# A change to a kernel

A Trainium2 kernel in raw Bass. Each change is traced through the code before it is run; then its result is given, and at the end why.

## The inputs

From the reference program:

~~~python
kernel_name = 'mk_flamingo_gated_d2_seqx_r4_1784e0'
~~~

The reference program's inputs, by name, type and shape:

~~~text
x: float32 [4, 512, 512]
itok_BxS_13_99985: int32 [4, 512]
ctx_2048: float32 [4, 512, 512]
g_xattn: float32 [2]
g_ffn: float32 [2]
L0_ffn_w_gate: float32 [2048, 512]
L0_ffn_w_up: float32 [2048, 512]
L0_ffn_w_down: float32 [512, 2048]
L1_xattn_gamma: float32 []
L1_ffn_gate_w: float32 [512, 64]
L1_ffn_bias: float32 [64]
L1_ffn_w_gate: float32 [64, 512, 192]
L1_ffn_w_up: float32 [64, 512, 192]
L1_ffn_w_down: float32 [64, 192, 512]
L1_ffn_ws_gate: float32 [512, 192]
L1_ffn_ws_up: float32 [512, 192]
L1_ffn_ws_down: float32 [192, 512]
~~~

## The kernel

This version passes the check below. Parts that the changes do not touch are left out, as marked.

~~~python
from contextlib import ExitStack, contextmanager
import numpy as np
import concourse.bass as bass
from concourse import mybir
F32 = mybir.dt.float32
BF16 = mybir.dt.bfloat16
FP8 = mybir.dt.float8e4
F32R = mybir.dt.float32r
I32 = mybir.dt.int32
I16 = mybir.dt.int16
ALU = mybir.AluOpType
ACT = mybir.ActivationFunctionType
AX = mybir.AxisListType
P = 128
D = 512
B, S = 4, 512
T = B * S
NT = T // P
KD = D // P
# ... lines 20 to 34 left out
HEADS = 8
DH = D // HEADS
# ... lines 37 to 41 left out
FR = F1 - P
ARENA_COLS = 14 * 1024
ROWS = T + CAP
RW = D + E1
def need(eng, sem, value):
    if isinstance(value, int) and value <= 0:
        return
    eng.wait_ge(sem, value)
def stand(eng):
    eng.nop(nofuse=True)
class Steps:
    def __init__(self, eng, sem, done=0):
        self.eng, self.sem, self.fixed = eng, sem, done
        self.turn, self.per = None, 0
    def link(self, ins, plain=False):
        ins.then_inc(self.sem, 1)
        self.fixed += 1
        self.eng.wait_ge(self.sem, self.fixed if self.turn is None else self.turn * self.per + self.fixed)
        if plain:
            stand(self.eng)
        return ins
    @contextmanager
    def loop(self, count, per):
        start = self.fixed
        with self.eng.Fori(0, count) as turn:
            self.turn, self.per = turn, per
            yield turn
            self.turn = None
        assert self.fixed - start == per, (self.fixed - start, per)
        self.fixed = start + count * per
def build(nc, x, ids, ctx, g_xattn, g_ffn, w_gate, w_up, w_down, gamma, gate_w, bias,
          ew_gate, ew_up, ew_down, sw_gate, sw_up, sw_down, out):
    x_v = x.rearrange("b (r p) d -> p (b r) d", p=P)
    ctx_v = ctx.rearrange("b (r p) d -> p (b r) d", p=P)
# ... lines 76 to 79 left out
    with ExitStack() as st:
        def sb(name, shape, dt=F32):
            return st.enter_context(nc.sbuf_tensor(name, shape, dt))
        def sem(name):
            return st.enter_context(nc.semaphore(name))
        chains = {}
        def steps(eng, name):
            if name not in chains:
                chains[name] = Steps(eng, sem(f"{name}_steps"))
            chains[name].eng = eng
            return chains[name]
        X = sb("X", [P, NT, D])
        CT = sb("CT", [P, B, KD, S])
        SLAB = sb("SLAB", [P, 48 * 256])
        XNT = sb("XNT", [P, KD, T])
        ident = sb("ident", [P, P])
# ... lines 96 to 100 left out
        tgate = sb("tgate", [P, 8])
        gam = sb("gam", [P, 1])
        stats = sb("stats", [P, NT, 6])
        mv = sb("mv", [P, NT, 2])
        rstd = sb("rstd", [P, NT])
# ... lines 106 to 108 left out
        place = ExitStack()
        whole = [place.enter_context(nc.sbuf_tensor("ARENA", [P, ARENA_COLS], F32))]
        used = [0]
        def arena(cols, dt=F32):
            a = whole[0][:, used[0]:used[0] + cols]
            used[0] += cols
            assert used[0] <= whole[0].shape[1], used[0]
            return a if dt is F32 else a.bitcast(dt)
# ... lines 117 to 120 left out
        def bank(n, m=1):
            return PS[:, 512 * n:512 * (n + m)]
# ... lines 123 to 150 left out
        with nc.Block() as block:
            @block.sync
            def _(sp):
                sp.dma_start(idi[0:NT, :], ids_v).then_inc(ids_in, 16)
                sp.dma_start(gates[:, 0:2], g_xattn.rearrange("(a n) -> a n", a=1).to_broadcast([P, 2])).then_inc(g_in, 16)
                sp.dma_start(gates[:, 2:4], g_ffn.rearrange("(a n) -> a n", a=1).to_broadcast([P, 2])).then_inc(g_in, 16)
                sp.dma_start(gam[:, :], gamma.rearrange("(a n) -> a n", a=1).to_broadcast([P, 1])).then_inc(g_in, 16)
                for g in range(4):
                    sp.dma_start(X[:, 4 * g:4 * g + 4, :], x_v[:, 4 * g:4 * g + 4, :]).then_inc(x_in[g], 16)
                for r in range(4):
                    sp.dma_start(cbuf[:, r, :], ctx_v[:, r, :]).then_inc(c_in[r], 16)
                with sp.Fori(1, B) as b:
                    for r in range(4):
                        sp.wait_ge(c_turned, b * 4 + (r - 3))
                        sp.dma_start(cbuf[:, r, :], ctx_v[:, bass.ds(b * 4 + r, 1), :]
                                     .rearrange("p a d -> p (a d)")).then_inc(c_in[r], 16)
            @block.gpsimd
            def _(pool):
# ... lines 169 to 183 left out
                def deviations(g):
# ... lines 185 to 187 left out
                    pool.tensor_tensor(rstd[:, four], rstd[:, four], neg_half[:, 0:1].to_broadcast([P, 4]), ALU.pow).then_inc(rstd_ready, 1)
# ... lines 189 to 207 left out
            def _(dve):
# ... lines 209 to 258 left out
                def normal_four(g):
                    dve.wait_ge(rstd_ready, g + 1)
                    for i in range(4 * g, 4 * g + 4):
                        need(dve, scattered[i % 8], 16 * (i // 8))
                        dve.tensor_scalar(hbuf[:, i % 8, :], X[:, i, :], mv[:, i, 0:1], rstd[:, i:i + 1],
                                          ALU.subtract, ALU.mult).then_inc(h_ready, 1)
# ... lines 265 to 284 left out
            def _(pe):
                pe.wait_ge(made, 1)
                pe.wait_ge(idf_ready, 1)
                pe.transpose(bank(0)[:, 0:NT], idf[0:NT, :], ident[0:NT, 0:NT]).then_inc(id_turned, 1)
# ... lines 289 to 305 left out
            def _(act):
                own = steps(act, "act")
                act.wait_ge(g_in, 48)
                own.link(act.activation(tgate[:, 0:4], gates[:, :], ACT.Tanh))
                own.link(act.activation(tgate[:, 4:5], tgate[:, 1:2], ACT.Copy, scale=gam[:, 0:1]))
                own.link(act.activation(tgate[:, 5:6], tgate[:, 2:3], ACT.Copy, scale=float(4 ** A_SHIFT)))
                with act.Fori(0, B) as b:
                    for r in range(4):
                        act.wait_ge(c_turned, b * 4 + (r + 1))
                        act.activation(CT[:, bass.ds(b, 1), :, r * P:(r + 1) * P].rearrange("p a k s -> p (a k) s"),
                                       bank(4 + r % 2).rearrange("p (k s) -> p k s", k=KD), ACT.Copy).then_inc(ct_out, 1)
# ... lines 317 to 353 left out
        def one(v, i):
            if isinstance(i, int):
                return v[:, i, :]
            return v[:, bass.ds(i, 1), :].rearrange("p a d -> p (a d)")
        def live(i, shift, low=0, high=NT):
            return not isinstance(i, int) or low <= i + shift < high
        def walk(eng, step, first, pairs, last):
            for j in range(first):
                step(j, j % 2)
            with eng.Fori(0, pairs) as turn:
                for par in range(2):
                    step(turn * 2 + (first + par), par)
            for j in range(first + 2 * pairs, last):
                step(j, j % 2)
        with nc.Block() as block:
            @block.sync
            def _(sp):
                def load_h(j, r):
                    sp.dma_start(hin[:, r, :], one(slot_in_v, j)).then_inc(h_in[r], 16)
                def load_w(n, par, c=None, r=None):
                    need(sp, wy_ready, n - 1)
                    sp.dma_start(wraw[:, par, 0:D], one(w_gate_v, n)).then_inc(w_in[par], 16)
                    sp.dma_start(wraw[:, par, D:2 * D], one(w_up_v, n)).then_inc(w_in[par], 16)
                    src = w_down_v[:, n // 4, n % 4, :] if c is None else \
                        w_down_v[:, bass.ds(c, 1), r, :].rearrange("p a d -> p (a d)")
                    sp.dma_start(wraw[:, par, 2 * D:3 * D], src).then_inc(w_in[par], 16)
                def store_y(j, par):
                    sp.wait_ge(y_out, j + 1)
                    sp.dma_start(one(slot_out_v, j), ysb[:, par, :]).then_inc(y_stored[par], 16)
# ... lines 383 to 417 left out
            def _(pe):
# ... lines 419 to 458 left out
                def step(j, par, r, count=None):
                    e_now, e_next = expert(j), expert(j + 1)
                    if not isinstance(j, int):
                        pe.wait_ge(h_in[r], count)
                    turn_h(j + 1, r)
                    turn_a(j, par)
                    z(j + 1, 1 - par, e_next)
                    y(j, par, e_now)
                    if not isinstance(j, int) or j < NT:
                        turn_w(j)
# ... lines 469 to 479 left out
            def _(act):
                def ht(j, par):
                    act.wait_ge(h_turned, j + 1)
                    need(act, z_done, j - 1)
                    act.activation(hT[:, par, :], bank(0), ACT.Copy).then_inc(ht_out, 1)
# ... lines 485 to 488 left out
                def at(j, par):
                    act.wait_ge(a_turned, j + 1)
                    need(act, y_done, j - 1)
                    act.activation(aT[:, par, :], bank(1), ACT.Copy).then_inc(at_out, 1)
                def y(j, par):
                    act.wait_ge(y_done, j + 1)
                    act.activation(ysb[:, par, :], bank(4 + par), ACT.Copy).then_inc(y_out, 1)
                def weights(n, c, r):
                    act.wait_ge(wq_turned, n + 1)
                    src = bank(6, 2).bitcast(BF16).rearrange("p (m k s) -> p m k s", m=4, k=KD)
                    cols = bass.ds(n * P, P) if not isinstance(n, int) else slice(n * P, n * P + P)
                    act.activation(WGT[:, :, cols], src[:, 0], ACT.Copy)
                    act.activation(WUT[:, :, cols], src[:, 1], ACT.Copy)
                    part = bass.ds(c * 4, 4) if not isinstance(c, int) else slice(4 * c, 4 * c + 4)
                    act.activation(WDT[:, part, r * P:(r + 1) * P], src[:, 2], ACT.Copy).then_inc(wq_out, 1)
                def step(j, q, turn=None):
                    par = q % 2
                    if live(j, 1, high=SLOTS):
                        ht(j + 1, 1 - par)
                    at(j, par)
                    if turn is not None:
                        weights(j - 1, turn if q else turn - 1, (q + 3) % 4)
                    elif 0 < j <= NT:
                        weights(j - 1, (j - 1) // 4, (j - 1) % 4)
                    if live(j, 1, high=SLOTS):
                        silu(j + 1, 1 - par)
                    if turn is None:
                        need(act, y_stored[par], 16 * (j // 2))
                    else:
                        act.wait_ge(y_stored[par], turn * 32 + 16 * (q // 2))
                    y(j, par)
# ... lines 520 to 529 left out
            def _(dve):
# ... lines 531 to 535 left out
                def scales(n, r, count=None):
# ... lines 537 to 540 left out
                    dve.tensor_scalar(winv[:, r, :].bitcast(I16), wm[:, r, :].bitcast(I16), -1.0, float(254 << 7),
                                      ALU.mult, ALU.add).then_inc(winv_ready, 1)
# ... lines 543 to 557 left out
                def step(j, q, count=None):
                    if live(j, 2):
                        scales(j + 2, (q + 2) % 4, count)
                    if live(j, 1):
                        sizes(j + 1, (q + 1) % 4)
                    if live(j, 0):
                        rounded_back(j, q % 4)
                    if live(j, 1, high=SLOTS):
                        product(j + 1, (q + 1) % 2)
# ... lines 567 to 578 left out
            def _(pool):
                def normal(n, r):
                    par = r % 2
                    pool.wait_ge(winv_ready, n + 1)
                    need(pool, wu_ready, n - 1)
                    stand(pool)
                    pool.tensor_tensor(blocks(wy[:, par, :]), blocks(wraw[:, par, :]), spread(winv[:, r, :]), ALU.mult).then_inc(wy_ready, 1)
                def push(n, par):
# ... lines 587 to 589 left out
                    pool.tensor_tensor(wu[:, par, :], ws[:, par, :], wy[:, par, :], ALU.add).then_inc(wu_ready, 1)
                def step(j, q):
                    if live(j, 2):
                        normal(j + 2, (q + 2) % 4)
                    if live(j, 1):
                        push(j + 1, (q + 1) % 2)
# ... lines 596 to 632 left out
        def part(a, i):
            return a[:, i:i + 1] if isinstance(i, int) else a[:, bass.ds(i, 1)]
        def flat(a, i, c):
            return a[:, i, c:c + 1] if isinstance(i, int) else a[:, bass.ds(i, 1), c:c + 1].rearrange("p a d -> p (a d)")
# ... lines 637 to 641 left out
        with nc.Block() as block:
            @block.gpsimd
            def _(pool):
# ... lines 645 to 670 left out
                def gather_four(g):
                    for i in range(4 * g, 4 * g + 4):
                        if g:
                            pool.wait_ge(yg_in[i % 4], 16 * g)
                        pool.indirect_dma_start(yg[:, i, :], None, slot_out,
                                                bass.IndirectOffsetOnAxis(ap=slot[:, i:i + 1], axis=0)).then_inc(yg_in[i % 4], 16)
# ... lines 677 to 682 left out
                def step(i, par):
                    if live(i, -1):
                        back_i(i - 1, 1, 1 - par)
                    if live(i, 1):
                        back_h(i + 1, 1 - par)
                    if live(i, 2):
                        deviation(i + 2, par)
                    if live(i, 0):
                        normal_i(i, 0, par)
                    if live(i, 2):
                        normal_h(i + 2)
                    if live(i, 0):
                        back_i(i, 0, par)
                        normal_i(i, 1, par)
# ... lines 697 to 706 left out
            def _(dve):
                own = steps(dve, "dve")
                def enter(i, r, count):
# ... lines 710 to 712 left out
                    own.link(dve.scalar_tensor_tensor(out=one(X, i), in0=one(yg, i), scalar=tgate[:, 0:1], in1=one(X, i),
                                                      op0=ALU.mult, op1=ALU.add), plain=True)
                    own.link(dve.bn_stats(st1[:, par, :], one(X, i)), plain=True)
                    dve.bn_aggr(mv1[:, par, :], st1[:, par, :]).then_inc(x1_ready, 1)
                def measure_h(i, par):
# ... lines 718 to 720 left out
                    own.link(dve.tensor_scalar(hn, one(X, i), mv1[:, par, 0:1], rs1[:, par:par + 1], ALU.subtract, ALU.mult))
                    own.link(dve.tensor_reduce(hmax, blocks(hn), AX.X, ALU.max, apply_absolute_value=True))
                    own.link(dve.tensor_scalar(hm[:, par, :].bitcast(I32), hmax.bitcast(I32), EXP_MASK, None, ALU.bitwise_and))
                    dve.tensor_scalar(hinv.bitcast(I32), hm[:, par, :].bitcast(I32), -1.0, MX_INV, ALU.mult, ALU.add).then_inc(hinv_ready, 1)
                def cast_h(i):
                    dve.wait_ge(hy_ready, i + 1)
                    need(dve, qh_ready, i)
                    stand(dve)
# ... lines 729 to 735 left out
                def measure_i(i, h, par):
# ... lines 737 to 739 left out
                    own.link(dve.tensor_reduce(imax, blocks(inter[:, par, h, :]), AX.X, ALU.max, apply_absolute_value=True))
                    own.link(dve.tensor_scalar(im[:, par, h, :].bitcast(I32), imax.bitcast(I32), EXP_MASK, None, ALU.bitwise_and))
                    dve.tensor_scalar(iinv[:, h, :].bitcast(I32), im[:, par, h, :].bitcast(I32), -1.0, MX_INV,
                                      ALU.mult, ALU.add).then_inc(iinv_ready, 1)
                def cast_i(i, h):
                    dve.wait_ge(iy_ready, i * 2 + (h + 1))
                    need(dve, iq_ready, i * 2 + (h - 1))
                    stand(dve)
                    dve.tensor_scalar(ic[:, h, :], iy[:, h, :], A_TOP, -A_TOP, ALU.min, ALU.max, saturate=False).then_inc(ic_ready, 1)
                def leave(i):
                    dve.wait_ge(down_done, i + 1)
                    own.link(dve.scalar_tensor_tensor(out=one(X, i), in0=bank(7), scalar=tgate[:, 5:6], in1=one(X, i),
                                                      op0=ALU.mult, op1=ALU.add), plain=True)
                    dve.bn_stats(one(stats, i), one(X, i)).then_inc(x2_ready, 1)
# ... lines 754 to 757 left out
                def step(i, par, r=None, count=None):
# ... lines 759 to 763 left out
                    if live(i, -2):
                        leave(i - 2)
# ... lines 766 to 780 left out
                with own.loop((NT - 4) // 4, 4 * 10) as turn:
# ... lines 782 to 785 left out
            @block.tensor
            def _(pe):
# ... lines 788 to 816 left out
                def step(i, par):
                    if live(i, 0):
                        gate_up(i, 0, par)
                        gate_up(i, 1, par)
                    if live(i, -1):
                        turn_i(i - 1, 0, 1 - par)
                    if live(i, 0):
                        gate_up(i, 2, par)
                        gate_up(i, 3, par)
                    if live(i, -1):
                        turn_i(i - 1, 1, 1 - par)
                    if live(i, 1):
                        turn_h(i + 1, 1 - par)
                    if live(i, -1):
                        down(i - 1)
                turn_h(0, 0)
                walk(pe, step, 2, (NT - 4) // 2, NT + 1)
            @block.scalar
            def _(act):
                def qt(i, par):
                    act.wait_ge(qh_turned, i + 1)
                    need(act, gu_done, i * 4 - 4)
                    act.activation(QT[:, par, :], bank(4).bitcast(BF16)[:, 0:D], ACT.Copy).then_inc(qt_out, 1)
                def silu(i, c):
                    act.wait_ge(gu_done, i * 4 + (c + 1))
                    need(act, inter_ready, i * 4 + (c - 1))
                    act.activation(gsil[:, c % 2, :], bank(c % 2), ACT.Silu, scale=float(2 ** A_SHIFT)).then_inc(gsil_ready, 1)
                def it(i, h):
                    act.wait_ge(it_turned, i * 2 + (h + 1))
                    need(act, down_done, i)
                    act.activation(IT[:, HI * h:HI * (h + 1)], bank(5 + h).bitcast(BF16), ACT.Copy).then_inc(it_out, 1)
                def step(i, par):
                    if live(i, 0):
                        silu(i, 0)
                        silu(i, 1)
                    if live(i, -1):
                        it(i - 1, 0)
                    if live(i, 0):
                        silu(i, 2)
                        silu(i, 3)
                    if live(i, 1):
                        qt(i + 1, 1 - par)
                    if live(i, -1):
# ... lines 860 to 892 stand in the diff
        ewd = [s[:, 2 * KD * F1:EW].rearrange("p (m d) -> p m d", m=2) for s in slabs]
        ew_gate_v = ew_gate.rearrange("e (p k) f -> p e (k f)", p=P)
        ew_up_v = ew_up.rearrange("e (p k) f -> p e (k f)", p=P)
        ew_down_v = ew_down.rearrange("e f d -> f e d")
        def hidden_product(pe, places, gate_up, part, rhs):
            for k in range(KD):
                for n in ((0,), (0, 1), (1,))[part]:
                    cols, dst = (slice(P, F1), places[part][n * FR:(n + 1) * FR]) if part == 1 else (slice(0, P), places[part])
                    last = pe.matmul(dst, gate_up[:, n, k, cols], rhs(k), start=(k == 0), stop=(k == KD - 1))
            return last
        def load_expert(sp, e, r):
            sp.dma_start(slabs[r][:, 0:KD * F1], one(ew_gate_v, e)).then_inc(ew_in[r], 16)
            sp.dma_start(slabs[r][:, KD * F1:2 * KD * F1], one(ew_up_v, e)).then_inc(ew_in[r], 16)
            sp.dma_start(ewd[r][:, 0, :], one(ew_down_v[0:P], e)).then_inc(ew_in[r], 16)
            sp.dma_start(ewd[r][0:FR, 1, :], one(ew_down_v[P:F1], e)).then_inc(ew_in[r], 16)
# ... lines 908 to 925 stand in the diff
                def deviations(tiles):
                    own.link(pool.tensor_scalar(rstd[:, tiles], mv[:, tiles, 1], EPS, None, ALU.add))
# ... lines 928 to 1135 stand in the diff
        sw_in, bias_in, zero2_set, spare_stored = sem("sw_in"), sem("bias_in"), sem("zero2_set"), sem("spare_stored")
        lg_done, lg_out, lg_turned, score_ready = sem("lg_done"), sem("lg_out"), sem("lg_turned"), sem("score_ready")
        rw_ready, rw_stored, key_ready, key_turned, key_out = (
            sem(n) for n in ("rw_ready", "rw_stored", "key_ready", "key_turned", "key_out"))
        list_ready, list_turned, idx_ready, iota2_set = sem("list_ready"), sem("list_turned"), sem("idx_ready"), sem("iota2_set")
        sgu_done, ssil_ready, ub_ready, hs_ready, sd_done, sh_ready, acc_ready = (
            sem(n) for n in ("sgu_done", "ssil_ready", "ub_ready", "hs_ready", "sd_done", "sh_ready", "acc_ready"))
        acc_stored = [sem(f"acc_stored{r}") for r in range(2)]
        place.close()
        place = st.enter_context(ExitStack())
        whole[0] = place.enter_context(nc.sbuf_tensor("ARENA5", [P, ARENA_COLS], F32))
        BIG = 1e30
        used[0] = 0
        NE = NT * E1
        wsgu = arena(2 * KD * F1).rearrange("p (n k f) -> p n k f", n=2, k=KD)
# ... lines 1151 to 1171 left out
        ct_flat = CT[:, :, :, :].rearrange("p b k s -> p (b k s)")
# ... lines 1173 to 1184 left out
        with nc.Block() as block:
            @block.sync
            def _(sp):
                sp.dma_start(gw, gate_w.rearrange("(p k) e -> p k e", k=KD)).then_inc(bias_in, 16)
                sp.dma_start(biasb, bias.rearrange("(a n) -> a n", a=1).to_broadcast([P, E1])).then_inc(bias_in, 16)
# ... lines 1190 to 1202 left out
                with sp.Fori(0, NT // 2) as turn:
                    for r in range(2):
                        sp.wait_ge(acc_ready, turn * 2 + (r + 1))
                        sp.dma_start(one(out_v, turn * 2 + r), accb[:, r, :]).then_inc(acc_stored[r], 16)
# ... lines 1207 to 1212 left out
            @block.gpsimd
            def _(pool):
                own = steps(pool, "pool")
# ... lines 1216 to 1220 left out
                for g in range(4):
                    four = slice(4 * g, 4 * g + 4)
                    pool.wait_ge(stats3_ready, g + 1)
                    own.link(pool.tensor_scalar(rstd[:, four], mv[:, four, 1], EPS, None, ALU.add))
                    pool.tensor_tensor(rstd[:, four], rstd[:, four], neg_half[:, 0:1].to_broadcast([P, 4]), ALU.pow).then_inc(rstd3_ready, 1)
                pool.wait_ge(spare_stored, 32)
                def chunk(g):
                    for m in range(2):
# ... lines 1229 to 1231 left out
                        rows_m = slice(0, (P, FR)[m])
                        pool.tensor_tensor(hs[rows_m, m, :], ssil[rows_m, m, :], ub[rows_m, m, :], ALU.mult).then_inc(hs_ready, 1)
                    for n in range(4):
# ... lines 1235 to 1237 left out
                        pool.tensor_tensor(accb[:, n % 2, :], one(X, i), sh[:, n % 2, :], ALU.add).then_inc(acc_ready, 1)
                chunk(0)
                with pool.Fori(1, GCH) as g:
                    chunk(g)
            @block.vector
            def _(dve):
                own = steps(dve, "dve")
                for i in range(NT):
                    last = dve.bn_aggr(mv[:, i, :], stats[:, i, :])
                    if i % 4 == 3:
                        last.then_inc(stats3_ready, 1)
                for i in range(NT):
# ... lines 1250 to 1254 left out
                    dve.tensor_scalar(xnb[:, i % 8, :], X[:, i, :], mv[:, i, 0:1], rstd[:, i:i + 1],
                                      ALU.subtract, ALU.mult).then_inc(xn_ready, 1)
                dve.wait_ge(bias_in, 32)
                def route(h):
                    first, count = NT // 2 * h, NT // 2
                    tiles = slice(first, first + count)
                    dve.wait_ge(score_ready, h + 1)
                    own.link(dve.tensor_tensor(sc_b[:, tiles], scores_sb[:, tiles], biasb.unsqueeze(1).to_broadcast([P, count, E1]), ALU.add))
# ... lines 1263 to 1265 left out
                    own.link(dve.tensor_reduce(g1, by_group, AX.X, ALU.max))
                    own.link(dve.tensor_tensor(tmp_group, by_group, spread(g1, PERG), ALU.is_equal))
                    own.link(dve.tensor_reduce(g2, tmp_group, AX.X, ALU.add))
                    own.link(dve.scalar_tensor_tensor(out=tmp_group, in0=tmp_group, scalar=-BIG, in1=by_group,
                                                      op0=ALU.mult, op1=ALU.add))
                    own.link(dve.tensor_reduce(g3, tmp_group, AX.X, ALU.max))
                    own.link(dve.tensor_scalar(g2, g2, 1.5, None, ALU.is_ge))
                    own.link(dve.tensor_tensor(g4, g1, g2, ALU.mult))
                    own.link(dve.tensor_scalar(g2, g2, -1.0, BIG, ALU.add, ALU.mult))
                    own.link(dve.tensor_tensor(g4, g4, g2, ALU.add))
                    own.link(dve.tensor_tensor(g3, g3, g4, ALU.max))
                    own.link(dve.memset(gext[:, tiles], BIG))
                    own.link(dve.tensor_tensor(gext[:, tiles, 0:GROUPS], gsm[:, 0, tiles], gsm[:, 2, tiles], ALU.add))
# ... lines 1279 to 1325 left out
            def _(pe):
# ... lines 1327 to 1397 left out
                pe.transpose(bank(3)[0:CAP, 0:E1], lists, ident[0:E1, 0:E1]).then_inc(list_turned, 1)
            @block.scalar
            def _(act):
                def columns_out(g):
                    for i in range(4 * g, 4 * g + 4):
                        act.wait_ge(xn_turned, i + 1)
                        act.activation(XNT[:, :, i * P:(i + 1) * P], bank(i % 2).rearrange("p (k s) -> p k s", k=KD), ACT.Copy).then_inc(xnt_out, 1)
                def logits_out(t):
                    act.wait_ge(lg_done, t + 1)
                    act.activation(lgb[:, t, :], bank(2), ACT.Copy).then_inc(lg_out, 1)
# ... lines 1408 to 1420 left out
                def shared_hidden(g, halves=(0, 1)):
                    for m in halves:
                        act.wait_ge(sgu_done, 2 * g + m + 1)
                        need(act, hs_ready, 2 * g)
                        if m == 0:
                            act.activation(ssil[:, 0, :], bank(0), ACT.Silu).then_inc(ssil_ready, 1)
                            act.activation(ub[:, 0, :], bank(1), ACT.Copy).then_inc(ub_ready, 1)
                        else:
                            act.activation(ssil[0:FR, 1, :], bank(6)[0:FR, :], ACT.Silu).then_inc(ssil_ready, 1)
                            act.activation(ub[0:FR, 1, :], bank(6)[FR:2 * FR, :], ACT.Copy).then_inc(ub_ready, 1)
                def shared_out(g):
                    for n in range(4):
# ... lines 1433 to 1435 left out
                        act.activation(sh[:, n % 2, :], bank(4 + i % 2), ACT.Copy, scale=tgate[:, 3:4]).then_inc(sh_ready, 1)
                def keys_out(h):
                    act.wait_ge(key_turned, h + 1)
                    act.activation(keys[:, h * T // 2:(h + 1) * T // 2], bank(2, 2)[0:E1, :], ACT.Copy).then_inc(key_out, 1)
# ... lines 1440 to 1464 left out
        with nc.Block() as block:
            @block.sync
            def _(sp):
                with sp.Fori(1, E1 // 4) as turn:
                    for r in range(4):
                        sp.wait_ge(y6_done, turn * 4 + (r - 3))
                        load_expert(sp, turn * 4 + r, r)
            @block.gpsimd
            def _(pool):
                def gather(e, r):
# ... lines 1475 to 1477 left out
                    pool.tensor_copy(cur[0:CAP, r:r + 1], part(idx[0:CAP, :], e)).then_inc(cur_ready, 1)
                    pool.wait_ge(cur_ready, gather_count(e))
                    stand(pool)
                    pool.indirect_dma_start(xg[0:CAP, r, :], None, rows,
                                            bass.IndirectOffsetOnAxis(ap=cur[0:CAP, r:r + 1], axis=0)).then_inc(g_in6[r], 16)
                def gather_count(e):
                    return e + 1 if isinstance(e, int) and e < 4 else e * 2 - 3
                def add(e, r):
                    need(pool, added, e * 16)
                    stand(pool)
                    pool.tensor_copy(cur[0:CAP, 4 + r:5 + r], part(idx[0:CAP, :], e)).then_inc(cur_ready, 1)
# ... lines 1489 to 1491 left out
                    pool.indirect_dma_start(out, bass.IndirectOffsetOnAxis(ap=cur[0:CAP, 4 + r:5 + r], axis=0),
                                            ob[0:CAP, r, :], None, compute_op=ALU.add).then_inc(added, 16)
# ... lines 1494 to 1508 left out
            def _(pe):
# ... lines 1510 to 1551 left out
            def _(act):
                def bt(e, par):
                    act.wait_ge(row_turned, e + 1)
                    need(act, gu6_done, e - 1)
                    act.activation(bT[:, par].rearrange("p k c -> p (k c)"), bank(par)[:, 0:KD * CAP], ACT.Copy).then_inc(bt_out, 1)
                def silu6(e, par):
# ... lines 1558 to 1560 left out
                    act.activation(uc[0:FR, par, :], bank(2 + par)[FR:2 * FR, CAP:2 * CAP], ACT.Copy).then_inc(sil6_ready, 1)
                def step(e, par):
                    bt(e + 2, par)
                    silu6(e + 1, 1 - par)
# ... lines 1565 to 1570 left out
            def _(dve):
# ... lines 1572 to 1620 left out
~~~

## The check

Each version is built for the chip and then run in the instruction-level simulator with its race detector on. The run must end, and the outputs must be finite and agree with the reference within bounds. A version can fail by a data race, a semaphore race, a deadlock, NaN or inf, wrong values, a read of memory that it has not written, or a refusal by the build. The simulator fills memory that was never written with NaN and refuses most reads of bytes that still belong to an earlier tile.

## Change 1, to the kernel above

~~~diff
--- before.py
+++ after.py
@@ -860,33 +860,30 @@
                         it(i - 1, 1)
                 qt(0, 0)
                 walk(act, step, 2, (NT - 4) // 2, NT + 1)
-        k_in = [sem(f"k_in{r}") for r in range(2)]
-        k_high_ready, k_low_ready, q_high_ready, q_low_ready = (
-            sem(n) for n in ("k_high_ready", "k_low_ready", "q_high_ready", "q_low_ready"))
-        stats2_ready, rstd2_ready, s_done, max_ready, e_ready, rec_ready, p_ready = (
-            sem(n) for n in ("stats2_ready", "rstd2_ready", "s_done", "max_ready", "e_ready", "rec_ready", "p_ready"))
-        p_turned, pt_out, vt_ready, pv_done, x3_ready = (
-            sem(n) for n in ("p_turned", "pt_out", "vt_ready", "pv_done", "x3_ready"))
+        k_in = [sem(f"k_in{r}") for r in range(4)]
+        stats2_ready, rstd2_ready, q_ready, s_done, max_ready, e_ready, rec_ready = (
+            sem(n) for n in ("stats2_ready", "rstd2_ready", "q_ready", "s_done", "max_ready", "e_ready", "rec_ready"))
+        p_turned, pt0_out, pt1_out, rec_spread, rec_out = (
+            sem(n) for n in ("p_turned", "pt0_out", "pt1_out", "rec_spread", "rec_out"))
+        pv_done, pv_scaled, x_added, x3_ready = (sem(n) for n in ("pv_done", "pv_scaled", "x_added", "x3_ready"))
         ew_in = [sem(f"ew_in{r}") for r in range(4)]
-        pp_ready = sem("pp_ready")
         place.close()
         place = ExitStack()
-        rounded = place.enter_context(nc.sbuf_tensor("ROUNDED", [P, 12 * D], F32R))
-        whole[0] = place.enter_context(nc.sbuf_tensor("ARENA4", [P, ARENA_COLS - 12 * D], F32))
+        whole[0] = place.enter_context(nc.sbuf_tensor("ARENA4", [P, ARENA_COLS], F32))
         used[0] = 0
-        k_high, k_low = (rounded[:, n * 4 * D:(n + 1) * 4 * D].rearrange("p (r h d) -> p r h d", r=2, h=2) for n in range(2))
-        q = rounded[:, 8 * D:12 * D].rearrange("p (h r d) -> p h r d", h=2, r=2)
-        k_raw = arena(4 * D).rearrange("p (r h d) -> p r h d", r=2, h=2)
-        qn = arena(D)
-        prob = arena(8 * D).rearrange("p (v c d) -> p v c d", v=4, c=2)
+        keys4 = arena(4 * D).rearrange("p (r d) -> p r d", r=4)
+        qn = arena(2 * D).rearrange("p (r d) -> p r d", r=2)
+        prob = arena(8 * D).rearrange("p (r h d) -> p r h d", r=4, h=2)
         PT = [[xnt_flat[:, (2 * h + r) * 4 * D:(2 * h + r + 1) * 4 * D].rearrange("p (k d) -> p k d", k=KD) for r in range(2)]
               for h in range(2)]
-        VT = arena(2 * D).rearrange("p (r k s) -> p r k s", r=2, k=KD)
-        nmax = arena(8).rearrange("p (v c) -> p v c", c=2)
-        esum = arena(8).rearrange("p (v c) -> p v c", c=2)
-        rec = arena(8).rearrange("p (v c) -> p v c", c=2)
-        ctx_h = ctx.rearrange("b (r h p) d -> p (b r) h d", h=2, p=DH)
+        nmax = arena(8).rearrange("p (r h) -> p r h", h=2)
+        esum = arena(16).rearrange("p (r h c) -> p r h c", r=2, h=2)
+        rec = arena(16).rearrange("p (r h c) -> p r h c", r=2, h=2)
+        rec_sb = arena(2 * D).rearrange("p (r d) -> p r d", r=2)
+        pv_sb = arena(2 * D).rearrange("p (r d) -> p r d", r=2)
         SCALE = 1.0 / DH ** 0.5
+        CH = D // P
+        STEPS4 = NT * CH
         EW = 2 * KD * F1 + 2 * D
         slabs = [SLAB[:, EW * r:EW * (r + 1)] for r in range(4)]
         ewgu = [s[:, 0:2 * KD * F1].rearrange("p (n k f) -> p n k f", n=2, k=KD) for s in slabs]
@@ -908,18 +905,13 @@
         with nc.Block() as block:
             @block.sync
             def _(sp):
-                def load_k(i, par):
-                    src = ctx_h[:, i] if isinstance(i, int) else ctx_h[:, bass.ds(i, 1)].rearrange("p a h d -> p (a h) d")
-                    for half in range(2):
-                        sp.dma_start(k_raw[half * DH:half * DH + DH, par], src).then_inc(k_in[par], 16)
-                load_k(0, 0)
-                load_k(1, 1)
+                for i in range(4):
+                    sp.dma_start(keys4[:, i, :], ctx_v[:, i, :]).then_inc(k_in[i], 16)
                 for r in range(4):
                     load_expert(sp, r, r)
-                with sp.Fori(1, NT // 2) as turn:
-                    for par in range(2):
-                        sp.wait_ge(k_low_ready, turn * 2 + (par - 1))
-                        load_k(turn * 2 + par, par)
+                for i in range(4, NT):
+                    sp.wait_ge(s_done, CH * (i - 3))
+                    sp.dma_start(keys4[:, i % 4, :], ctx_v[:, i, :]).then_inc(k_in[i % 4], 16)
             @block.gpsimd
             def _(pool):
                 own = steps(pool, "pool")
@@ -928,208 +920,144 @@
                     own.link(pool.tensor_tensor(rstd[:, tiles], rstd[:, tiles],
                                                 neg_half[:, 0:1].to_broadcast([P, tiles.stop - tiles.start]), ALU.pow))
                     pool.tensor_scalar(rstd[:, tiles], rstd[:, tiles], SCALE, None, ALU.mult).then_inc(rstd2_ready, 1)
-                def low_keys(i, par):
-                    pool.wait_ge(k_high_ready, i + 1)
-                    pool.tensor_tensor(k_low[:, par], k_raw[:, par], k_high[:, par].bitcast(F32), ALU.subtract).then_inc(k_low_ready, 1)
-                def low_queries(i, par):
-                    if isinstance(i, int) and i == 1:
-                        pool.wait_ge(rstd2_ready, 2)
-                    else:
-                        pool.wait_ge(pp_ready, i * 2 - 2)
-                    pool.wait_ge(q_high_ready, i + 1)
-                    for h in range(2):
-                        own_h, other = slice(h * DH, h * DH + DH), slice((1 - h) * DH, (1 - h) * DH + DH)
-                        pool.tensor_tensor(q[other, h, par, :], qn[own_h, :], q[own_h, h, par, :].bitcast(F32),
-                                           ALU.subtract).then_inc(q_low_ready, 1)
-                        pool.wait_ge(q_low_ready, i * 2 + (h + 1))
-                def normal(i, v):
-                    pool.wait_ge(rec_ready, i * 4 + (v + 1))
-                    stand(pool)
-                    for c in range(2):
-                        last = pool.tensor_tensor(prob[:, v, c, :], prob[:, v, c, :], rec[:, v, c:c + 1].to_broadcast([P, D]), ALU.mult)
-                    last.then_inc(pp_ready, 1)
-                def step(i, par):
-                    if live(i, -1):
-                        normal(i - 1, 3)
-                    if live(i, 1):
-                        low_queries(i + 1, 1 - par)
-                    if live(i, 0):
-                        normal(i, 1)
-                    if live(i, 1, low=2):
-                        low_keys(i + 1, 1 - par)
                 pool.wait_ge(stats2_ready, 1)
                 deviations(slice(0, 4))
-                low_keys(0, 0)
-                low_keys(1, 1)
                 pool.wait_ge(stats2_ready, 2)
                 deviations(slice(4, NT))
-                walk(pool, step, 2, (NT - 4) // 2, NT + 1)
+                for i in range(NT):
+                    pool.wait_ge(pv_scaled, i + 1)
+                    pool.tensor_tensor(X[:, i, :], X[:, i, :], pv_sb[:, i % 2, :], ALU.add).then_inc(x_added, 1)
             @block.vector
             def _(dve):
-                own = steps(dve, "dve")
                 for i in range(NT):
                     last = dve.bn_aggr(mv[:, i, :], stats[:, i, :])
                     if i in (3, NT - 1):
                         last.then_inc(stats2_ready, 1)
-                def high_keys(i, par):
-                    dve.wait_ge(k_in[par], i * 16 + (16 if par else 32) if not isinstance(i, int) else 32 * (i // 2 + 1))
-                    need(dve, s_done, i * 4 - 4)
-                    dve.tensor_scalar(k_high[:, par], k_raw[:, par], 1.0, None, ALU.mult).then_inc(k_high_ready, 1)
-                def queries(i, par):
-                    need(dve, q_low_ready, i * 2)
-                    own.link(dve.tensor_scalar(qn, one(X, i), flat(mv, i, 0), part(rstd, i), ALU.subtract, ALU.mult))
-                    need(dve, s_done, i * 4 - 4)
+                def queries(i):
+                    dve.wait_ge(rstd2_ready, 1 if i < 4 else 2)
+                    need(dve, s_done, CH * (i - 1))
+                    dve.tensor_scalar(qn[:, i % 2, :], X[:, i, :], mv[:, i, 0:1], rstd[:, i:i + 1],
+                                      ALU.subtract, ALU.mult).then_inc(q_ready, 1)
+                def largest(s):
+                    dve.wait_ge(s_done, s + 1)
+                    need(dve, e_ready, s - 3)
+                    dve.tensor_reduce(nmax[:, s % 4, :], bank(2 * (s % 2), 2).rearrange("p (h d) -> p h d", h=2), AX.X, ALU.max,
+                                      negate=True).then_inc(max_ready, 1)
+                def inverse(i):
+                    dve.wait_ge(e_ready, CH * i + CH)
+                    need(dve, rec_spread, i - 1)
+                    dve.reciprocal(rec[:, i % 2].rearrange("p h c -> p (h c)"),
+                                   esum[:, i % 2].rearrange("p h c -> p (h c)")).then_inc(rec_ready, 1)
+                def pt1(s):
+                    i, c = s // CH, s % CH
+                    dve.wait_ge(p_turned, 2 * s + 2)
+                    if c == 0:
+                        need(dve, pv_done, i - 1)
+                    dve.tensor_copy(PT[1][i % 2][:, :, c * P:(c + 1) * P],
+                                    bank(5).rearrange("p (k d) -> p k d", k=KD)).then_inc(pt1_out, 1)
+                def scaled(i):
+                    dve.wait_ge(pv_done, i + 1)
+                    dve.wait_ge(rec_out, i + 1)
+                    need(dve, x_added, i - 1)
+                    dve.tensor_tensor(pv_sb[:, i % 2, :], rec_sb[:, i % 2, :], bank(6 + i % 2), ALU.mult).then_inc(pv_scaled, 1)
+                def measured(i):
+                    dve.wait_ge(x_added, i + 1)
+                    dve.bn_stats(stats[:, i, :], X[:, i, :]).then_inc(x3_ready, 1)
+                queries(0)
+                for s in range(STEPS4 + 8):
+                    i, c = s // CH, s % CH
+                    if s < STEPS4:
+                        if c == 1 and i + 1 < NT:
+                            queries(i + 1)
+                        largest(s)
+                    if 2 <= s < STEPS4 + 2:
+                        pt1(s - 2)
+                    if c == 0 and 1 <= i <= NT:
+                        inverse(i - 1)
+                    if c == 2 and i >= 2 and i - 2 < NT:
+                        scaled(i - 2)
+                    if c == 3 and i >= 2 and i - 2 < NT:
+                        measured(i - 2)
+            @block.tensor
+            def _(pe):
+                def scores(s):
+                    i, c = s // CH, s % CH
+                    if c == 0:
+                        pe.wait_ge(k_in[i % 4], 16 * (i // 4) + 16)
+                        pe.wait_ge(q_ready, i + 1)
+                    need(pe, e_ready, s - 1)
                     for h in range(2):
                         rows_h = slice(h * DH, h * DH + DH)
-                        last = dve.tensor_scalar(q[rows_h, h, par, :], qn[rows_h, :], 1.0, None, ALU.mult)
-                    last.then_inc(q_high_ready, 1)
-                def largest(i, v):
-                    dve.wait_ge(s_done, i * 4 + (v + 1))
-                    dve.tensor_reduce(nmax[:, v, :], bank(2 * (v % 2), 2).rearrange("p (c d) -> p c d", c=2), AX.X, ALU.max,
-                                      negate=True).then_inc(max_ready, 1)
-                def inverse(i, v):
-                    dve.wait_ge(e_ready, i * 4 + (v + 1))
-                    dve.reciprocal(rec[:, v, :], esum[:, v, :]).then_inc(rec_ready, 1)
-                    if v % 2 == 0:
-                        dve.wait_ge(rec_ready, i * 4 + (v + 1))
-                        for c in range(2):
-                            last = dve.tensor_scalar(prob[:, v, c, :], prob[:, v, c, :], rec[:, v, c:c + 1], None, ALU.mult)
-                        last.then_inc(p_ready, 1)
-                def leave(i):
-                    dve.wait_ge(pv_done, i + 1)
-                    own.link(dve.scalar_tensor_tensor(out=one(X, i), in0=bank(6), scalar=tgate[:, 4:5], in1=one(X, i),
-                                                      op0=ALU.mult, op1=ALU.add), plain=True)
-                    dve.bn_stats(one(stats, i), one(X, i)).then_inc(x3_ready, 1)
-                def step(i, par):
-                    if live(i, 1):
-                        queries(i + 1, 1 - par)
-                    if live(i, -1):
-                        inverse(i - 1, 3)
-                    if live(i, 0):
-                        largest(i, 0)
-                        largest(i, 1)
-                        inverse(i, 0)
-                    if live(i, -2):
-                        leave(i - 2)
-                    if live(i, 0):
-                        largest(i, 2)
-                        inverse(i, 1)
-                    if live(i, 1, low=2):
-                        high_keys(i + 1, 1 - par)
-                    if live(i, 0):
-                        largest(i, 3)
-                        inverse(i, 2)
-                high_keys(0, 0)
-                high_keys(1, 1)
-                dve.wait_ge(rstd2_ready, 1)
-                queries(0, 0)
-                dve.wait_ge(q_high_ready, 1)
-                for h in range(2):
-                    own_h, other = slice(h * DH, h * DH + DH), slice((1 - h) * DH, (1 - h) * DH + DH)
-                    dve.tensor_tensor(q[other, h, 0, :], qn[own_h, :], q[own_h, h, 0, :].bitcast(F32),
-                                      ALU.subtract).then_inc(q_low_ready, 1)
-                step(0, 0)
-                step(1, 1)
-                dve.wait_ge(rstd2_ready, 2)
-                with own.loop((NT - 4) // 2, 2 * 2) as turn:
-                    for par in range(2):
-                        step(turn * 2 + (par + 2), par)
-                for i in range(NT - 2, NT + 2):
-                    step(i, i % 2)
-            @block.tensor
-            def _(pe):
-                def scores(i, v, par):
-                    need(pe, e_ready, i * 4 + (v - 1))
-                    for c in range(2):
-                        col = (v % 2) * 2 + c
-                        for n, keys_part in enumerate((k_high, k_low)):
-                            last = pe.matmul(bank(2 * (v % 2) + c), q[:, v // 2, par, col * P:(col + 1) * P],
-                                             keys_part[:, par, v // 2, :], start=(n == 0), stop=(n == 1))
+                        last = pe.matmul(bank(2 * (s % 2) + h), qn[rows_h, i % 2, c * P:(c + 1) * P], keys4[rows_h, i % 4, :],
+                                         start=True, stop=True)
                     last.then_inc(s_done, 1)
-                def turn_p(i, v):
-                    if v % 2 == 0:
-                        pe.wait_ge(p_ready, i * 2 + (v // 2 + 1))
-                    else:
-                        pe.wait_ge(pp_ready, i * 2 + (v // 2 + 1))
-                    need(pe, pt_out, i * 4 + v)
-                    for k in range(KD):
-                        for c in range(2):
-                            at = bank(4, 2)[:, (2 * k + c) * P:(2 * k + c + 1) * P]
-                            last = pe.transpose(at, prob[:, v, c, k * P:(k + 1) * P], ident[:, :])
-                    last.then_inc(p_turned, 1)
-                def values(i, par, half):
-                    if half == 0:
-                        pe.wait_ge(pt_out, i * 4 + 4)
-                        pe.wait_ge(vt_ready, i + 1)
-                        need(pe, x3_ready, i)
-                    for k in range(2 * half, 2 * half + 2):
+                def turn_p(s):
+                    pe.wait_ge(e_ready, s + 1)
+                    for h, out_before in enumerate((pt0_out, pt1_out)):
+                        need(pe, out_before, s)
+                        if h == 0:
+                            need(pe, rec_out, (s + 2 - 3) // CH)
+                        for k in range(KD):
+                            last = pe.transpose(bank(4 + h)[:, k * P:(k + 1) * P], prob[:, s % 4, h, k * P:(k + 1) * P], ident[:, :])
+                        last.then_inc(p_turned, 1)
+                def spread_rec(i):
+                    pe.wait_ge(rec_ready, i + 1)
+                    pe.wait_ge(pt0_out, min(CH * (i + 1) + 1, STEPS4))
+                    for c in range(CH):
                         for h in range(2):
-                            last = pe.matmul(bank(6)[h * DH:h * DH + DH, :], VT[:, par, k, h * DH:h * DH + DH], PT[h][par][:, k, :],
-                                             start=(k == 0), stop=(k == KD - 1))
-                    if half == 1:
+                            last = pe.matmul(bank(4)[h * DH:h * DH + DH, c * P:(c + 1) * P],
+                                             rec[:, i % 2, h, c:c + 1].to_broadcast([P, DH]), ident[:, :], start=True, stop=True)
+                    last.then_inc(rec_spread, 1)
+                def values(i, k):
+                    if k == 0:
+                        pe.wait_ge(pt0_out, CH * i + CH)
+                        pe.wait_ge(pt1_out, CH * i + CH)
+                        need(pe, pv_scaled, i - 1)
+                    b, r = i // 4, i % 4
+                    for h in range(2):
+                        last = pe.matmul(bank(6 + i % 2)[h * DH:h * DH + DH, :], CT[:, b, k, r * P + h * DH:r * P + h * DH + DH],
+                                         PT[h][i % 2][:, k, :], start=(k == 0), stop=(k == KD - 1))
+                    if k == KD - 1:
                         last.then_inc(pv_done, 1)
-                def step(i, par):
-                    if live(i, 0):
-                        pe.wait_ge(k_low_ready, i + 1)
-                        pe.wait_ge(q_low_ready, i * 2 + 2)
-                        scores(i, 0, par)
-                        scores(i, 1, par)
-                    if live(i, -1):
-                        turn_p(i - 1, 2)
-                        turn_p(i - 1, 3)
-                    if live(i, 0):
-                        scores(i, 2, par)
-                        turn_p(i, 0)
-                    if live(i, -1):
-                        values(i - 1, 1 - par, 0)
-                    if live(i, 0):
-                        scores(i, 3, par)
-                    if live(i, -1):
-                        values(i - 1, 1 - par, 1)
-                    if live(i, 0):
-                        turn_p(i, 1)
-                walk(pe, step, 2, (NT - 4) // 2, NT + 1)
+                for s in range(STEPS4 + 6):
+                    if s < STEPS4:
+                        scores(s)
+                    if 2 <= s < STEPS4 + 2:
+                        turn_p(s - 2)
+                    if s >= 6:
+                        values((s - 6) // CH, (s - 6) % CH)
+                    if s % CH == 2 and s >= CH:
+                        spread_rec(s // CH - 1)
             @block.scalar
             def _(act):
-                def exps(i, v):
-                    act.wait_ge(max_ready, i * 4 + (v + 1))
-                    need(act, p_turned, i * 4 + (v - 3))
-                    for c in range(2):
-                        last = act.activation(prob[:, v, c, :], bank(2 * (v % 2) + c), ACT.Exp, bias=nmax[:, v, c:c + 1],
-                                              accum_out=esum[:, v, c:c + 1])
+                def exps(s):
+                    i, c = s // CH, s % CH
+                    act.wait_ge(max_ready, s + 1)
+                    need(act, p_turned, 2 * (s - 4) + 2)
+                    if c == 0:
+                        need(act, rec_ready, i - 1)
+                    for h in range(2):
+                        last = act.activation(prob[:, s % 4, h, :], bank(2 * (s % 2) + h), ACT.Exp, bias=nmax[:, s % 4, h:h + 1],
+                                              accum_out=esum[:, i % 2, h, c:c + 1])
                     last.then_inc(e_ready, 1)
-                def pt(i, v, par):
-                    act.wait_ge(p_turned, i * 4 + (v + 1))
-                    if v == 0:
+                def pt0(s):
+                    i, c = s // CH, s % CH
+                    act.wait_ge(p_turned, 2 * s + 1)
+                    if c == 0:
                         need(act, pv_done, i - 1)
-                    cols = slice((v % 2) * 2 * P, (v % 2) * 2 * P + 2 * P)
-                    act.activation(PT[v // 2][par][:, :, cols], bank(4, 2).rearrange("p (k d) -> p k d", k=KD), ACT.Copy).then_inc(pt_out, 1)
-                def vt(i, b, r):
-                    need(act, pv_done, i - 1)
-                    src = CT[:, b, :, r * P:(r + 1) * P] if isinstance(b, int) else \
-                        CT[:, bass.ds(b, 1), :, r * P:(r + 1) * P].rearrange("p a k s -> p (a k) s")
-                    act.activation(VT[:, r % 2], src, ACT.Copy).then_inc(vt_ready, 1)
-                def step(i, b, r):
-                    if live(i, -1):
-                        pt(i - 1, 2, 1 - r % 2)
-                    if live(i, 0):
-                        exps(i, 0)
-                    if live(i, -1):
-                        pt(i - 1, 3, 1 - r % 2)
-                    if live(i, 0):
-                        exps(i, 1)
-                        vt(i, b, r)
-                        pt(i, 0, r % 2)
-                        exps(i, 2)
-                        exps(i, 3)
-                        pt(i, 1, r % 2)
-                step(0, 0, 0)
-                step(1, 0, 1)
-                with act.Fori(0, 3) as b:
-                    for n in range(4):
-                        step(b * 4 + (n + 2), b if n < 2 else b + 1, (n + 2) % 4)
-                for i in range(NT - 2, NT + 1):
-                    step(i, i // 4, i % 4)
+                    act.activation(PT[0][i % 2][:, :, c * P:(c + 1) * P], bank(4).rearrange("p (k d) -> p k d", k=KD),
+                                   ACT.Copy).then_inc(pt0_out, 1)
+                def rec_rows(i):
+                    act.wait_ge(rec_spread, i + 1)
+                    need(act, pv_scaled, i - 1)
+                    act.activation(rec_sb[:, i % 2, :], bank(4), ACT.Copy, scale=tgate[:, 4:5]).then_inc(rec_out, 1)
+                for s in range(STEPS4 + 4):
+                    if s % CH == 3 and s >= CH:
+                        rec_rows(s // CH - 1)
+                    if 2 <= s < STEPS4 + 2:
+                        pt0(s - 2)
+                    if s < STEPS4:
+                        exps(s)
         stats3_ready, rstd3_ready, xn_ready, xn_turned, xnt_out = (
             sem(n) for n in ("stats3_ready", "rstd3_ready", "xn_ready", "xn_turned", "xnt_out"))
         xn_stored = [sem(f"xn_stored{r}") for r in range(4)]
~~~

### Trace

1. The diff, in order.
 - Setup hunk: `k_in` becomes 4 semaphores; `q_ready`, `pt0_out`, `pt1_out`, `rec_spread`, `rec_out`, `pv_scaled` and `x_added` come in; the high/low, `p_ready`, `pt_out`, `vt_ready` and `pp_ready` semaphores go. `ROUNDED` goes. `keys4`, a two-slot `qn`, `prob`, `esum`, `rec`, `rec_sb` and `pv_sb` sit in `ARENA4`. CH = 4, STEPS4 = 64.
 - sync: whole key tiles load into `keys4[:, i % 4]`.
 - gpsimd: key and query splitting goes; it adds `pv_sb` into X.
 - vector: queries, maxima, reciprocals, `pt1` from bank 5, `scaled` from banks 6/7, `measured`.
 - tensor: scores to banks 0-3, transposes to banks 4/5, reciprocal spread to bank 4, values to banks 6/7.
 - scalar: exps, `pt0` from bank 4, `rec_rows` from bank 4.

2. Space and names. The arena sum is 2048+1024+4096+8+16+16+1024+1024 = 9256 columns of 14336, and the old two tensors also totalled 14336. PT covers 4 × 2048 = 8192 columns, all of XNT. Semaphores go from 19 to 20 in this hunk. The block no longer calls `steps(dve, ...)`, yet the chain keeps `fixed` in its object, so later blocks continue from the true count. No space or naming fault follows.

3. Keys. Tile i lands in slot i % 4; `sp.wait_ge(s_done, CH * (i - 3))`. For i = 4 this is 4, the end of tile 0; for i = 15 it is 48, the end of tile 11, the former owner of slot 3. The PE waits `16 * (i // 4) + 16`: 16 for tile 0, 64 for tile 15. Can two DMAs be in flight on one semaphore? The next is issued only after `s_done`, whose matmuls followed the earlier full 16. Rows 64h to 64h+63 of a `ctx_v` tile are the same rows `ctx_h` named for half h, so the keys are the same.

4. Scores. The matmul takes K = 64 from partitions 0 or 64, M = 128, N = 512, and both operands start on the same partition. Do two row tiles share a bank? The Trainium skill's PSUM page reports a collision when different row tiles of one tiling mode write one bank × quadrant at the same time. Here h picks the bank, `2 * (s % 2) + h`: h = 0 uses banks 0 and 2, h = 1 uses 1 and 3. They never meet. Reuse of a pair waits `e_ready` ≥ s-1, that is exps(s-2), which itself waited for `max_ready`. Both readers are done.

5. Queries and maxima. `queries(i)` overwrites the slot of tile i-2 and waits `s_done` ≥ 4(i-1), its last step. `rstd2_ready` 1 or 2 also orders the mv reads, since pool waited for `stats2_ready` from bn_aggr. `nmax[s % 4]` waits `e_ready` ≥ s-3, i.e. exps(s-4). These are the right counts.

6. Probabilities. `need(act, p_turned, 2 * (s - 4) + 2)`: at s = 4 it is 2, both halves of step 0; at s = 63 it is 120, both halves of step 59. `esum[i % 2]` waits `rec_ready` ≥ i-1, the reciprocal of tile i-2. All eight sums are written by the four steps before `inverse(i)` waits `e_ready` ≥ 4i+4. No unwritten read occurs.

7. Bank 4 has two uses; can a transpose overwrite the spread reciprocals or the reverse? `spread_rec(0)` runs at loop 6 after turn_p(4), and waits `pt0_out` ≥ 5, so pt0(4) has read the bank. The next writer is turn_p(5), with `need(pe, rec_out, (s + 2 - 3) // CH)` = 1, so rec_rows(0) has finished. turn_p(4) itself needs (3)//4 = 0. A middle case, turn_p(33), needs 8, the count after rec_rows(7). Last: spread_rec(15) at loop 66 waits min(65, 64) = 64, and pt0(63) is the 64th. Scalar issues rec_rows(0) at loop 7 before pt0(5), which depends on turn_p(5), so no cycle forms. Bank 4 is closed by those three waits.

8. Bank 5: turn_p(s) for h = 1 waits `pt1_out` ≥ s; vector's pt1(s) waits `p_turned` ≥ 2s+2, and scalar's pt0 waits 2s+1. PE matmuls complete in program order by the Trainium skill's tensor page, so odd counts mean half 0. PSUM readers and writers stay apart.

9. Values. PT slots are reused after `pv_done` ≥ i-1, tile i-2. `values(i, 0)` waits 4i+4 on both copies and `pv_scaled` ≥ i-1 for bank 6 + i % 2. The halves write partitions 0-63 and 64-127, so the open accumulation groups sit in different quadrants, and `start` at k = 0 clears only its own. The lhsT, `CT[:, b, k, r*P + h*DH: ...]`, holds the bytes VT formerly copied. For i = 15, b = 3 and r = 3, the range stays within 512.

10. Normalisation. The spread multiplies a [128, 64] step-0 copy of `rec[:, i % 2, h, c]` with identity: output row m, column n is rec[n, h, c]. Query c*128+n is also the PV column, and row h*64+m belongs to half h, so the division reaches the proper entries. Each write has start=True in separate columns or, for the two halves of one c, separate partitions (0-63 and 64-127), and nothing accumulates. The operands are fp32, N = 128. The page does not forbid a step-0 stationary pattern; its stationary column-step range concerns fast weight load, and FP32 does not trigger that. `rec_rows` multiplies by `tgate[:, 4:5]`, the factor the old leave used.

11. Tail buffers. `rec_sb` waits `pv_scaled` ≥ i-1, `rec` waits `rec_spread` ≥ i-1, `pv_sb` waits `x_added` ≥ i-1: each names the use two tiles back. `scaled` has one PSUM input, legal for vector. Pool's add is SBUF only, after `pv_scaled`, and vector's earlier query read precedes that increment. `measured` waits `x_added` ≥ i+1 before bn_stats. The `stand` that preceded bn_stats before sits in register-indexed loops; here every wait and index is a Python integer.

12. Progress. At vector loop 4i+2, scaled(i-2) needs values(i-2, 3), PE loop 4i+1, and rec_rows(i-2), scalar loop 4i-1; neither asks vector for anything later. The PE at loop 6 waits inverse(0), vector loop 4, and pt0(4), scalar loop 6, ahead of rec_rows. Ends: vector's 72 trips reach measured(15) at 71, PE's 70 reach values(15, 3) at 69, scalar's 68 reach rec_rows(15) at 67. All counts are reached.

13. Weighing. The riskiest new access is the reciprocal spread into bank 4 between transposes; `pt0_out` ≥ 4(i+1)+1 before and the `rec_out` need after close it. A smaller doubt is the builder taking the step-0 stationary operand. The forecast is a pass.

Verdict before the run: it passes the check (chance of passing: 85 in 100).

### Result

The version passed the check. It also gave the right result on a Trainium2 chip.

## Why change 1 passed

A near version deadlocked:

~~~text
DeadlockException: Deadlock detected!
simulate(): machine quiescent with 41 timeline(s) still parked — deadlock:
  The program has branches, so an instruction said to be still to come may never run.
  Core 0: PE is stuck at I-6390 (Matmult, 
~~~

From that version to this one:

~~~diff
--- before.py
+++ after.py
@@ -1003,5 +1003,5 @@
                 def spread_rec(i):
                     pe.wait_ge(rec_ready, i + 1)
-                    pe.wait_ge(pt0_out, CH * (i + 1) + 1)
+                    pe.wait_ge(pt0_out, min(CH * (i + 1) + 1, STEPS4))
                     for c in range(CH):
                         for h in range(2):
~~~

The weakest place is bank 4, which carries both the transposes for half 0 and the spread reciprocals. `spread_rec(i)` follows `turn_p(4i+4)` on the PE and must wait until scalar's `pt0` has copied that step out, so its count is `CH * (i + 1) + 1`: 5 for tile 0, 61 for tile 14. Tile 15 has no later transpose. The formula gives 65, but scalar runs `pt0` only for steps 0 to 63, so `pt0_out` ends at 64. `min(CH * (i + 1) + 1, STEPS4)` makes the last wait 64, which `pt0(63)` meets.

The near version waits for 65. Its message reports the PE stuck at a Matmult. The message does not print the wait, but the only differing line makes it likely the first matmul of `spread_rec(15)`. Then `rec_spread` and `rec_out` stay short of 16, and `scaled(15)` with its followers cannot run.

In the other direction, `need(pe, rec_out, (s + 2 - 3) // CH)` keeps `turn_p(5)` off the bank until `rec_rows(0)` has read it. The deciding rule, that a wait must not exceed the increments ever issued, comes from the code; the deadlock message agrees.

The trace in hindsight. Step 7 decided it: it computed "min(65, 64) = 64" and named `pt0(63)` as the 64th increment, exactly where the near version stops. Two passages rested on inference. Step 10 took the step-0 stationary operand `rec[:, i % 2, h, c:c + 1].to_broadcast([P, DH])` as legal because "The page does not forbid" it; the build, simulator and chip runs settle that for this kernel. Step 11 explained the missing `stand` before bn_stats by Python-integer indices; the passing build and right chip result show it was not needed here, though not that this is the reason. Step 12's end trips (72, 70 and 68) recount correctly.

To carry over. When a wait in a software-pipelined loop counts one step beyond its own tile, compute it for the last tile and compare it with the total increments the producer's loop issues.
